# A change to a kernel

A Trainium2 kernel in raw Bass. Each change is traced through the code before it is run; then its result is given, and at the end why.

## The inputs

From the reference program:

~~~python
kernel_name = 'mk_sandwich_d1_jaxref_r8_5bbef2'
~~~

The reference program's inputs, by name, type and shape:

~~~text
L0_attn_hidden_states: float32 [1, 1024, 512]
L0_attn_in_proj_w: float32 [18560, 512]
L0_attn_conv_w: float32 [10240, 1, 4]
L0_attn_conv_b: float32 [10240]
L0_attn_dt_bias: float32 [128]
L0_attn_A_log: float32 [128]
L0_attn_D: float32 [128]
L0_attn_norm_weight: float32 [8192]
L0_attn_out_proj_w: float32 [512, 8192]
L0_ffn_W_gate: float32 [1376, 512]
L0_ffn_W_up: float32 [1376, 512]
L0_ffn_W_down: float32 [512, 1376]
~~~

## The kernel

This version passes the check below. Parts that the changes do not touch are left out, as marked.

~~~python
from contextlib import ExitStack
import concourse.bass as bass
from concourse import mybir
F32 = mybir.dt.float32
F32R = mybir.dt.float32r
BF16 = mybir.dt.bfloat16
ALU = mybir.AluOpType
ACT = mybir.ActivationFunctionType
P = 128
L = 1024
NC = L // P
HID = 512
# ... lines 13 to 15 left out
G = 8
TAPS = 4
UP = 4
# ... lines 19 to 21 left out
BANK = 512
EPS = 1e-5
DFF = 1376
FT = -(-DFF // P)
KR = 24
KS = KR + 12
def wait(eng, sem, value):
    if isinstance(value, int) and value <= 0:
        return
    eng.wait_ge(sem, value)
# ... lines 32 to 36 left out
        last = pe.matmul(out, w_lo[:, w], x_hi[:, kc, cols], start=False, stop=(kc == KC - 1))
# ... lines 38 to 42 left out
def build(nc, x, w_bcdt, w_main, w_ffn, w_down, bc_par, conv_par, norm_w, dt_bias, a_log,
          ident_c, tri_c, after_c, ones_c, rows_c, out):
    ctx = ExitStack()
    with ctx:
# ... lines 47 to 51 left out
        psum = ctx.enter_context(nc.psum_tensor("psum", [P, 8 * BANK], F32))
        def banks(b, n=1):
            return psum[:, b * BANK:(b + n) * BANK]
        xT_hi = sb("xT_hi", [P, KC, L], F32R)
        xT_lo = sb("xT_lo", [P, KC, L], F32R)
        acc = sb("acc", [P, NC, HID], F32)
# ... lines 58 to 83 left out
        f_bn, f_st, f_var, f_rstd, f_n1, f_add, f_xn = (
            sem("f_" + n) for n in ("bn", "st", "var", "rstd", "n1", "add", "xn"))
# ... lines 86 to 90 left out
def row_stats(dve, src, stats, mv, tiles, s_bn, s_st, count):
    for t in tiles:
        last = dve.bn_stats(stats[:, t, :], src(t))
    last.then_inc(s_bn, 1)
    dve.wait_ge(s_bn, count)
    for t in tiles:
        last = dve.bn_aggr(mv[:, t, :], stats[:, t, :])
    last.then_inc(s_st, 1)
def row_deviation(act, mv, rstd, eps_t, tiles, s_st, s_var, count):
    ts = slice(tiles[0], tiles[-1] + 1)
    act.wait_ge(s_st, count)
    act.activation(rstd[:, ts], mv[:, ts, 1], ACT.Sqrt, bias=eps_t[:, :]).then_inc(s_var, 1)
def normalise(dve, dst, src, mv, rstd, tiles, s_var, s_rstd, count, s_done):
    ts = slice(tiles[0], tiles[-1] + 1)
# ... lines 105 to 107 left out
    for t in tiles:
        dve.tensor_scalar(dst(t), src(t), mv[:, t, 0:1], rstd[:, t:t + 1], ALU.subtract, ALU.mult)\
# ... lines 110 to 117 left out
        last = pe.transpose(banks(4 + t % 4)[:, kc * P:(kc + 1) * P], src[:, t, kc * P:(kc + 1) * P], ident[:, :])
    last.then_inc(s_xt, 1)
def rows_hi(act, t, xT_hi, banks, s_xt, s_xh):
    act.wait_ge(s_xt, t + 1)
    act.activation(xT_hi[:, :, t * P:(t + 1) * P], banks(4 + t % 4).rearrange("p (k t) -> p k t", k=KC),
                   ACT.Copy).then_inc(s_xh, 1)
def rows_lo(dve, t, xT_hi, xT_lo, banks, s_xh, s_xl):
    dve.wait_ge(s_xh, t + 1)
    dve.tensor_tensor(xT_lo[:, :, t * P:(t + 1) * P], banks(4 + t % 4).rearrange("p (k t) -> p k t", k=KC),
                      xT_hi[:, :, t * P:(t + 1) * P].bitcast(F32), ALU.subtract).then_inc(s_xl, 1)
class Between:
    def __init__(self, a):
        self.acc, self.rows, self.mv, self.rstd, self.stats, self.eps_t = (
            a[n] for n in ("acc", "rows_sb", "mv", "rstd", "stats", "eps_t"))
        self.xT_hi, self.xT_lo, self.banks, self.ident = (a[n] for n in ("xT_hi", "xT_lo", "banks", "ident"))
        self.x, self.bn, self.st, self.var, self.rs, self.n1, self.added, self.xn = (
            a["f_" + n] for n in ("x", "bn", "st", "var", "rstd", "n1", "add", "xn"))
        self.xt, self.xh, self.xl = a["f_xt"], a["f_xh"], a["f_xl"]
    @staticmethod
    def count(norm, p):
        return 4 * (p // 2) + 2 * norm + p % 2 + 1
    def block_tile(self, t):
        return self.acc[:, t, :]
    def rows_tile(self, t):
        return self.rows[:, t, :]
    def vector_norm0(self, dve, half):
        pairs = (2 * half, 2 * half + 1)
        for p in pairs:
            row_stats(dve, self.block_tile, self.stats, self.mv, pair(p), self.bn, self.st, self.count(0, p))
        for p in pairs:
            normalise(dve, self.block_tile, self.block_tile, self.mv, self.rstd, pair(p), self.var, self.rs,
                      self.count(0, p), self.n1)
    def vector_norm1(self, dve, half):
        pairs = (2 * half, 2 * half + 1)
        for p in pairs:
            dve.wait_ge(self.added, p + 1)
            row_stats(dve, self.block_tile, self.stats, self.mv, pair(p), self.bn, self.st, self.count(1, p))
# ... lines 155 to 160 stand in the diff
        for p in (2 * half, 2 * half + 1):
            pool.wait_ge(self.x[p], 16)
            pool.wait_ge(self.n1, 2 * p + 2)
# ... lines 164 to 174 stand in the diff
        for t in range(4 * half, 4 * half + 4):
            transpose_rows(pe, t, self.rows, self.banks, self.ident, self.xn, self.xl, self.xt)
def ffn_split_hi(act, a, n, s_mm):
    act.wait_ge(a["f_raw"][n % 4], 16 * (n // 4 + 1))
    wait(act, s_mm, n - 1)
    act.activation(a["w_hi"][n % 2][:, :], a["w_raw"][n % 4][:, :], ACT.Copy).then_inc(a["f_hi"], 1)
def ffn_split_lo(dve, a, n):
    dve.wait_ge(a["f_hi"], n + 1)
    dve.tensor_tensor(a["w_lo"][n % 2][:, :], a["w_raw"][n % 4][:, :], a["w_hi"][n % 2][:, :].bitcast(F32),
                      ALU.subtract).then_inc(a["f_lo"], 1)
def prologue(nc, a):
    x, w_bcdt = a["x"], a["w_bcdt"]
    bcg_dram, acs_dram, banks, psum = a["bcg_dram"], a["acs_dram"], a["banks"], a["psum"]
    xT_hi, xT_lo, acc, ident, tri, ones = (a[n] for n in ("xT_hi", "xT_lo", "acc", "ident", "tri", "ones"))
    dts_dram, w_main = a["dts_dram"], a["w_main"]
    w_hi, w_lo, w_raw, hb, mv, rstd, eps_t, x_sb, stats = (
        a[n] for n in ("w_hi", "w_lo", "w_raw", "hb", "mv", "rstd", "eps_t", "rows_sb", "stats"))
    sums_mv, sums_st, half_st, rows_f = (a[n] for n in ("sums_mv", "sums_st", "half_st", "rows_f"))
    ctx = ExitStack()
    with ctx:
        def sb(name, shape, dt):
            return ctx.enter_context(nc.sbuf_tensor(name, shape, dt))
        def sem(name):
            return ctx.enter_context(nc.semaphore("p_" + name))
        xn = sb("pxn", [P, NC, HID], F32)
        after = sb("pafter", [P, P], F32)
        bias = sb("pbias", [P, 1], F32)
        alog_b = sb("palog", [P, HEADS], F32)
        zr = sb("pzr", [P, L], F32)
        e = sb("pe_", [P, L], F32)
        w1 = sb("pw1", [P, L], F32)
        ln = sb("pln", [P, L], F32)
        d = sb("pd", [P, L], F32)
        m0 = sb("pm0", [P, L], F32)
# ... lines 209 to 223 left out
        s_hi, s_lo, s_mm = sem("hi"), sem("lo"), sem("mm")
# ... lines 225 to 236 left out
        with nc.Block() as block:
            @block.sync
            def _(sp):
# ... lines 240 to 267 left out
                def group(g, tiles, before):
                    if tiles:
                        sp.wait_ge(s_lo, 2 * g + 3)
                        sp.dma_start(w_raw[0][:, :], w_bcdt[2 * g + 4]).then_inc(s_raw[0], 16)
                    if tiles == 2:
                        sp.wait_ge(s_lo, 2 * g + 4)
                        sp.dma_start(w_raw[1][:, :], w_bcdt[2 * g + 5]).then_inc(s_raw[1], 16)
                    if not tiles:
# ... lines 276 to 278 left out
                    if tiles:
# ... lines 280 to 286 left out
                    if tiles:
# ... lines 288 to 332 left out
            def split_hi(act, n, slot, raw_count):
                wait(act, s_raw[slot], 16 * raw_count)
                wait(act, s_mm, n - 1)
                act.activation(w_hi[slot][:, :], w_raw[slot][:, :], ACT.Copy).then_inc(s_hi, 1)
            def next_hi(act, n):
                act.wait_ge(a["hs_raw"][n], 16)
                act.wait_ge(s_mm, 2 * G + 1)
                act.activation(w_hi[n][:, :], w_raw[n][:, :], ACT.Copy).then_inc(a["hs_hi"], 1)
            def next_lo(dve, n):
                dve.wait_ge(a["hs_hi"], n + 1)
                dve.tensor_tensor(w_lo[n][:, :], w_raw[n][:, :], w_hi[n][:, :].bitcast(F32),
                                  ALU.subtract).then_inc(a["hs_lo"], 1)
            def split_lo(dve, n, slot):
                dve.wait_ge(s_hi, n + 1)
                dve.tensor_tensor(w_lo[slot][:, :], w_raw[slot][:, :], w_hi[slot][:, :].bitcast(F32),
                                  ALU.subtract).then_inc(s_lo, 1)
            @block.scalar
            def _(act):
# ... lines 351 to 361 left out
                split_hi(act, 0, 0, 1)
                high(1)
                split_hi(act, 1, 1, 1)
# ... lines 365 to 368 left out
                act.wait_ge(s_mm, 1)
# ... lines 370 to 372 left out
                split_hi(act, 2, 0, 2)
                act.wait_ge(s_soft, 2)
                act.activation(ln[:, :], w1[:, :], ACT.Ln).then_inc(s_act, 1)
                def dt_rows():
                    act.wait_ge(s_dtt, 1)
                    act.activation(dt_t[:, :, :], banks(0, 2).rearrange("p (c h) -> p c h", h=HEADS), ACT.Copy)\
                       .then_inc(s_dtv, 1)
                def decays():
# ... lines 381 to 388 left out
                    act.activation(part[0][:, :], banks(2, 2), ACT.Copy).then_inc(s_parta, 1)
                def last_tr():
                    act.wait_ge(s_tr, G)
                    act.wait_ge(s_stb, 16 * (G - 1))
                    act.activation(b_st[:, :, :], TR.rearrange("p (c n) -> p c n", n=P), ACT.Copy)\
                       .then_inc(s_tev, 1)
                def group(g, more, before, with_decays=False):
                    if before:
                        split_hi(act, 2 * g + 2, 0, g + 2)
                    for k in range(2):
                        m = 2 * g + k
                        act.wait_ge(s_mm, m + 2)
                        if k and not more:
                            next_hi(act, 0)
                        if not k and more:
                            split_hi(act, 2 * g + 3, 1, g + 2)
# ... lines 405 to 417 left out
                        if not k and before:
                            act.wait_ge(s_tr, g)
                            wait(act, s_stb, 16 * (g - 1))
                            act.activation(b_st[:, :, :], TR.rearrange("p (c n) -> p c n", n=P), ACT.Copy)\
# ... lines 422 to 436 left out
            def _(dve):
# ... lines 438 to 458 left out
                split_lo(dve, 0, 0)
                low(1)
                norm(3)
                split_lo(dve, 1, 1)
# ... lines 463 to 465 left out
                dve.wait_ge(s_mm, 1)
# ... lines 467 to 475 left out
                split_lo(dve, 2, 0)
                step(dve.tensor_scalar(d[:, :], w1[:, :], 1.0, None, ALU.subtract))
                step(dve.tensor_scalar(m0[:, :], d[:, :], 0.0, None, ALU.is_equal))
                step(dve.tensor_tensor(d[:, :], d[:, :], m0[:, :], ALU.add))
                def invert(h):
                    cols = slice(h * BANK, (h + 1) * BANK)
# ... lines 482 to 487 left out
                def cumulate():
                    a_dt()
                    dve.wait_ge(s_parta, 1)
                    dve.tensor_tensor(rest[:, :], banks(2, 2), part[0][:, :], ALU.subtract).then_inc(s_keep, 1)
                def tables():
# ... lines 493 to 497 left out
                    dve.tensor_tensor(part[2][:, :], rest[:, :], part[1][:, :], ALU.subtract).then_inc(s_keep, 1)
# ... lines 499 to 503 left out
                def group(g, more, before, chores=(None, None, None)):
                    if before:
                        split_lo(dve, 2 * g + 2, 0)
                    for k in range(2):
                        m = 2 * g + k
                        if not k and more:
                            split_lo(dve, 2 * g + 3, 1)
# ... lines 511 to 526 left out
                def mask_products(g):
                    dve.wait_ge(s_gm, g + 1)
                    wait(dve, s_stg, 16 * g)
# ... lines 530 to 547 left out
            def _(pe):
                pe.wait_ge(s_const, 16)
                def dt_half(h):
                    pe.wait_ge(s_xl, 4 * h + 4)
                    return project(pe, banks(h), w_hi[0], w_lo[0], xT_hi, xT_lo, slice(h * BANK, (h + 1) * BANK))
# ... lines 553 to 560 left out
                dt_half(1).then_inc(s_mm, 1)
# ... lines 562 to 567 left out
                def cumulate():
# ... lines 569 to 572 left out
                    for n in range(2):
                        last = pe.matmul(banks(2 + n), ones[:, :], fl[:, n * BANK:(n + 1) * BANK],
                                         start=True, stop=True)
                    last.then_inc(s_cum, 1)
                    for n in range(2):
                        last = pe.matmul(banks(n), after[:, :], fl[:, n * BANK:(n + 1) * BANK],
# ... lines 579 to 585 left out
                def proj(g, k):
                    n = 2 * g + k + 1
                    pe.wait_ge(s_lo, n + 1)
                    wait(pe, s_cv, 2 * g + k - 1)
                    for h in range(2):
                        last = project(pe, U[k][:, h * BANK:(h + 1) * BANK], w_hi[n0(k)], w_lo[n0(k)],
                                       xT_hi, xT_lo, slice(h * BANK, (h + 1) * BANK))
                    last.then_inc(s_mm, 1)
                def n0(k):
                    return 1 - k
                def transposes(g):
                    pe.wait_ge(s_silu, 2 * g + 1)
                    wait(pe, s_tev, g)
# ... lines 599 to 606 left out
                def b_c(g):
                    pe.wait_ge(s_silu, 2 * g + 2)
                    wait(pe, s_gmv, g)
# ... lines 610 to 618 left out
                def next_tile(n):
                    pe.wait_ge(a["hs_lo"], n + 1)
                    pe.wait_ge(s_cv, 2 * G - 1 + n)
                    for h in range(2):
                        last = project(pe, U[n][:, h * BANK:(h + 1) * BANK], w_hi[n], w_lo[n],
                                       xT_hi, xT_lo, slice(h * BANK, (h + 1) * BANK))
# ... lines 625 to 645 left out
def heads(nc, a):
# ... lines 647 to 649 left out
    x, hst, between = a["x"], a["rows_sb"], Between(a)
    xT_hi, xT_lo, acc, ident, ones = (a[n] for n in ("xT_hi", "xT_lo", "acc", "ident", "ones"))
    w_hi, w_lo, w_raw, hb, eps_t = (a[n] for n in ("w_hi", "w_lo", "w_raw", "hb", "eps_t"))
    ctx = ExitStack()
    with ctx:
# ... lines 655 to 671 left out
        g_hi = [sb(f"g_hi{s}", [P, BANK], F32R) for s in range(2)]
        g_lo = [sb(f"g_lo{s}", [P, BANK], F32R) for s in range(2)]
# ... lines 674 to 677 left out
        s_hi, s_lo, s_mm = a["hs_hi"], a["hs_lo"], a["hs_mm"]
# ... lines 679 to 687 left out
        s_ghi, s_glo, s_rp, s_rv, s_rq, s_rr, s_acc = (
# ... lines 689 to 696 left out
        AHEAD = 6
# ... lines 698 to 714 left out
        with nc.Block() as block:
            @block.sync
            def _(sp):
                def load_w(J, n):
                    src = n if n < 2 * UT else 2 * UT + (n - 2 * UT) % G
                    wait(sp, s_lo, JW * J + n - 3)
                    sp.dma_start(w_raw[n % 4][:, :], w_main[J, src]).then_inc(s_raw[n % 4], 16)
                def load_bcg(J, q, c):
                    wait(sp, s_yd, done8(J, q, max(c - 1, 0)))
                    sp.dma_start(bcg[c % 2][:, :, :, :], bcg_dram[c, :, UP * q:UP * q + UP, :, :])\
                      .then_inc(s_bcg[c % 2], 16)
                def unit(J, q):
                    first = UT * q
                    sp.wait_ge(a["s_pat"], 3)
                    wait(sp, s_yd, done8(J, q, 0))
# ... lines 730 to 745 left out
                def norm_group(J, loaded):
                    if not loaded:
                        for n in range(UP):
                            load_w(J, n)
                        wait(sp, s_skip, 8 * J)
                        sp.dma_start(cpar[:, :, :], a["conv_par"][J]).then_inc(s_cpar, 16)
                    wait(sp, s_yd, done8(J, 0, 0))
                    sp.dma_start(dts[:, :, :, :], dts_dram[J]).then_inc(s_dts, 16)
                    wait(sp, s_lo, JW * J)
# ... lines 755 to 765 left out
            def split_hi(act, J, n):
                s = n % 2
                act.wait_ge(s_raw[n % 4], 16 * (JW // 4) * J + 16 * (n // 4 + 1))
                wait(act, s_mm, JW * J + n - 1)
                if n < 2 * UT:
                    ins = act.activation(w_hi[s][:, :], w_raw[n % 4][:, :], ACT.Copy)
                else:
                    i = (n - 2 * UT) % G
                    ins = act.activation(w_hi[s][:, :], w_raw[n % 4][:, :], ACT.Copy, scale=nwt[:, i:i + 1])
                ins.then_inc(s_hi, 1)
            def split_lo(dve, J, n):
                s = n % 2
                dve.wait_ge(s_hi, JW * J + n + 1)
                if n < 2 * UT:
                    ins = dve.tensor_tensor(w_lo[s][:, :], w_raw[n % 4][:, :], w_hi[s][:, :].bitcast(F32),
                                            ALU.subtract)
                else:
                    i = (n - 2 * UT) % G
                    ins = dve.scalar_tensor_tensor(w_lo[s][:, :], w_raw[n % 4][:, :], nwt[:, i:i + 1],
                                                   w_hi[s][:, :].bitcast(F32), ALU.mult, ALU.subtract)
                ins.then_inc(s_lo, 1)
            @block.scalar
            def _(act):
                def evacuate(J, q, i):
                    act.wait_ge(s_tr, tile4(J, q, i) + 1)
                    if i == 0:
                        wait(act, s_xdt, done8(J, q, 0))
                        wait(act, s_xdec, done7(J, q, 0))
                    act.activation(hst[:, :, i * P:(i + 1) * P], TR.rearrange("p (c n) -> p c n", n=P), ACT.Copy)\
                       .then_inc(s_tev, 1)
                def abs_sums(J, q, c):
                    act.wait_ge(s_d, done8(J, q, c) + 1)
                    act.activation(D, D, ACT.Abs).then_inc(s_dabs, 1)
                def exp_sums(J, q, c):
                    wait(act, s_yd, done8(J, q, max(c - 1, 0)))
# ... lines 801 to 803 left out
                    if c:
                        wait(act, s_t1, done7(J, q, max(c - 2, 0)))
                        act.wait_ge(s_e, done7(J, q, c))
                        act.activation(edec[c % 2][:, :], EB, ACT.Exp).then_inc(s_eexp, 1)
                def evacuate_gate(J, q, j):
                    i = j // 2
                    if j % 2:
                        act.wait_ge(s_mm, JW * J + UT * q + UP + i + 1)
                    else:
                        act.wait_ge(s_g, tile4(J, q, i) + 1)
                        wait(act, s_sa, summed(J, 0, i) if q else 7 * J)
                        if q and i == 0:
                            act.wait_ge(s_xg, tile4(J, 0, 0) + 1)
                    act.activation(gate[:, i, (j % 2) * BANK:(j % 2 + 1) * BANK], GATE[j % 2], ACT.Copy)\
                       .then_inc(s_gev, 1)
                def gate_silu(J, q, i):
                    act.activation(gate[:, i, :], gate[:, i, :], ACT.Silu).then_inc(s_gs, 1)
                def square(J, q, i):
                    act.wait_ge(s_xg, tile4(J, q, i) + 1)
                    if q == 0 and i == 0:
                        wait(act, s_rp, J)
                        dst = sq_acc[:, :]
                    else:
                        dst = gate[:, i, :]
                    act.activation(dst, hsc[:, 4 * q + i, :], ACT.Square).then_inc(s_sq, 1)
                def unit(J, q, started):
                    first = UT * q
                    if q == 0:
                        if not started:
                            split_hi(act, J, 0)
                            split_hi(act, J, 1)
                        act.wait_ge(s_cpar, 16 * J + 16)
                    for i in range(UP):
                        m = tile4(J, q, i)
                        act.wait_ge(s_mm, JW * J + first + i + 1)
                        wait(act, s_tr, m - 1 if i >= 2 else tile4(J, q, 0))
                        wait(act, s_skip, m - 1 if i >= 2 else tile4(J, q, 0))
                        if i or not started:
                            act.activation(hb[i % 2][:, :], U[i % 2], ACT.Identity,
                                           bias=cpar[:, 4 * q + i, TAPS:TAPS + 1],
                                           scale=cpar[:, 4 * q + i, TAPS - 1:TAPS]).then_inc(s_tap, 1)
                        if i >= 2:
                            evacuate(J, q, i - 2)
                        split_hi(act, J, first + i + 2)
                        if q and i >= 2:
                            square(J, 0, i - 2)
                        if q:
                            if i == 0:
                                act.wait_ge(s_gev, done8(J, q, 0))
                                gate_silu(J, 0, 0)
# ... lines 854 to 863 stand in the diff
                    evacuate(J, q, UP - 1)
                    exp_sums(J, q, 0)
                    evacuate_gate(J, q, 1)
                    split_hi(act, J, first + UP + 2)
                    evacuate_gate(J, q, 2)
                    if q:
                        square(J, 0, UP - 2)
                        square(J, 0, UP - 1)
                    for c in range(NC):
                        if c + 1 < NC:
                            abs_sums(J, q, c + 1)
                            exp_sums(J, q, c + 1)
                        if c in FOLLOW:
                            evacuate_gate(J, q, FOLLOW[c])
                        if c in SPLIT:
                            if q and c == 4:
                                act.wait_ge(s_nwt, 16 * J + 16)
                            split_hi(act, J, first + UP + 3 + SPLIT[c])
                        if q and c in (5, 6):
                            product_hi(J, c - 5)
                def product_hi(J, k):
                    half, i = divmod(k, G)
                    wait(act, s_mm, JW * J + (2 * UT if k >= 2 else 0) + k - 1)
                    act.wait_ge(s_xg, tile4(J, 0, max(i, UP - 1)) + 1)
                    act.activation(g_hi[k % 2][:, :], hsc[:, i, half * BANK:(half + 1) * BANK], ACT.Copy)\
                       .then_inc(s_ghi, 1)
                def norm_group(J, started):
                    unit(J, 0, started)
                    unit(J, 1, False)
                    for k in range(-1, 2 * G):
                        if 2 <= k + 1 < 2 * G:
                            split_hi(act, J, 2 * UT + k + 1)
                            product_hi(J, k + 1)
                        if k == -1:
# ... lines 898 to 915 stand in the diff
                    if c == 0:
                        dve.wait_ge(s_tev, tile4(J, q, UP))
                        dve.wait_ge(s_dts, 16 * J + 16)
                    wait(dve, s_yd, done8(J, q, max(c - 1, 0)))
                    dve.tensor_tensor(pairs(xdt[c % 2][:, :]), pairs(hst[:, c, :]), by_head(0, c, q),
                                      ALU.mult).then_inc(s_xdt, 1)
                def decay_products(J, q, c):
                    dve.wait_ge(s_dexp, done8(J, q, c) + 1)
                    dve.wait_ge(s_bcg[c % 2], 16 * (8 * J + 4 * q + c // 2 + 1))
                    v = m_t[c % 2][:, :, :].rearrange("p r (i l) -> p r i l", i=UP)
                    dve.tensor_tensor(v, v, bcg[c % 2][:, :, 2, :].unsqueeze(1).to_broadcast([P, 2, UP, P]),
                                      ALU.mult).then_inc(s_m, 1)
                def gate_y(J, q, i):
                    if i == 0:
                        dve.wait_ge(s_y1, done8(J, q, NC))
                        dve.wait_ge(s_y2, done7(J, q, NC - 1))
# ... lines 932 to 944 stand in the diff
                        m = tile4(J, q, i)
                        dve.wait_ge(s_tap, m + 1)
                        for s in range(1, TAPS):
                            if started and not i:
                                break
                            dve.scalar_tensor_tensor(hb[i % 2][:, s:], U[i % 2][:, :L - s],
                                                     cpar[:, 4 * q + i, TAPS - 1 - s:TAPS - s],
                                                     hb[i % 2][:, s:], ALU.mult, ALU.add)\
                               .then_inc(s_taps[s - 1], 1)
                            if s < TAPS - 1:
                                dve.wait_ge(s_taps[s - 1], m + 1)
                        split_lo(dve, J, first + i + 2)
                        if q:
                            gate_y(J, 0, i)
                    scale_dt(J, q, 0)
                    decay_products(J, q, 0)
                    split_lo(dve, J, first + UP + 2)
                    dve.wait_ge(s_skip, tile4(J, q, UP))
                    for c in range(NC):
                        y = hsc[:, 4 * q:4 * q + UP, tok(c)]
                        if c + 1 < NC:
                            scale_dt(J, q, c + 1)
                        if c:
                            dve.wait_ge(s_yo, done7(J, q, c))
                            dve.wait_ge(s_eexp, done7(J, q, c))
                            wait(dve, s_y2, done7(J, q, c - 1))
                            dve.tensor_tensor(y_off[:, :], YO, edec[c % 2][:, :], ALU.mult).then_inc(s_t1, 1)
                        if c < NC - 1:
                            dve.wait_ge(s_s, done7(J, q, c + 1))
                            if c:
                                dve.wait_ge(s_carry, done6(J, q, c))
                                ins = dve.tensor_tensor(state[(c + 1) % 2][:, :], carried[:, :], ST, ALU.add)
                            else:
                                ins = dve.tensor_copy(state[1][:, :], ST)
# ... lines 979 to 985 left out
                            dve.wait_ge(s_y1, done8(J, q, c) + 1)
                            dve.wait_ge(s_t1, done7(J, q, c))
                            dve.tensor_tensor(y, y, y_off[:, :].rearrange("p (i l) -> p i l", i=UP), ALU.add)\
                               .then_inc(s_y2, 1)
                        if c in SPLIT:
                            split_lo(dve, J, first + UP + 3 + SPLIT[c])
                        if q and c in (5, 6):
                            product_lo(J, c - 5)
                def product_lo(J, k):
                    half, i = divmod(k, G)
                    dve.wait_ge(s_ghi, 16 * J + k + 1)
                    dve.tensor_tensor(g_lo[k % 2][:, :], hsc[:, i, half * BANK:(half + 1) * BANK],
                                      g_hi[k % 2][:, :].bitcast(F32), ALU.subtract).then_inc(s_glo, 1)
                def norm_group(J, started):
                    if not started:
                        split_lo(dve, J, 0)
                        split_lo(dve, J, 1)
                    if not started:
                        add_rows(J - 1, 1)
                    unit(J, 0, started)
                    unit(J, 1, False)
                    for k in range(-1, 2 * G):
                        if 2 <= k + 1 < 2 * G:
                            split_lo(dve, J, 2 * UT + k + 1)
                            product_lo(J, k + 1)
                        if 0 <= k + 1 < UP:
                            gate_y(J, 1, k + 1)
                        if k == AHEAD + 1:
                            dve.wait_ge(s_rp, J + 1)
                            dve.tensor_scalar(rs[:, :], banks(0)[:, 0:NC], 1.0 / (G * P), EPS,
                                              ALU.mult, ALU.add).then_inc(s_rv, 1)
                        if k == AHEAD + 4:
                            dve.wait_ge(s_rq, J + 1)
# ... lines 1019 to 1033 stand in the diff
                    if c == 0:
                        pool.wait_ge(s_tev, tile4(J, q, UP))
                        pool.wait_ge(s_dts, 16 * J + 16)
                    wait(pool, s_s, done7(J, q, max(c - 1, 0)))
                    pool.tensor_tensor(pairs(xdec[c % 2][:, :]), pairs(hst[:, c, :]), by_head(1, c, q),
                                       ALU.mult).then_inc(s_xdec, 1)
                def add_squares(J, q, i):
                    pool.wait_ge(s_sq, tile4(J, q, i) + 1)
                    wait(pool, s_sa, summed(J, q, i) - 1)
                    pool.tensor_tensor(sq_acc[:, :], sq_acc[:, :], gate[:, i, :], ALU.add).then_inc(s_sa, 1)
                def unit(J, q):
                    for i in range(UP):
                        if q and i == 3:
                            add_squares(J, 0, 1)
                        pool.wait_ge(s_silu, tile4(J, q, i) + 1)
                        if i == 0 and q == 0:
                            wait(pool, s_glo, 16 * J)
                        pool.tensor_tensor(hsc[:, 4 * q + i, :], hb[i % 2][:, :],
                                           cpar[:, 4 * q + i, TAPS + 1:TAPS + 2].to_broadcast([P, L]),
                                           ALU.mult).then_inc(s_skip, 1)
                    scale_decay(J, q, 0)
                    for c in range(NC - 1):
                        if c + 1 < NC - 1:
                            scale_decay(J, q, c + 1)
                        if q and c < 2:
                            add_squares(J, 0, c + 2)
                        if c:
                            pool.wait_ge(s_state, done7(J, q, c))
                            pool.tensor_tensor(pairs(carried[:, :]), pairs(state[c % 2][:, :]),
                                               by_head(2, c, q), ALU.mult).then_inc(s_carry, 1)
                def norm_group(J):
                    unit(J, 0)
                    unit(J, 1)
                    for i in range(UP):
# ... lines 1068 to 1077 left out
                between.gpsimd(pool, 0)
            @block.tensor
            def _(pe):
                def transposes(J, q, i):
# ... lines 1082 to 1085 left out
                    elif q == 0:
                        wait(pe, s_acc, 2 * J)
# ... lines 1088 to 1098 left out
                def sum_starts(J, q, c):
                    wait(pe, s_eexp, done7(J, q, c - 1))
                    pe.matmul(EB, half_st[:, :], sums_mv[:, :, tok(c)], start=True, stop=True).then_inc(s_e, 1)
                def hs_tile(J, q, i):
# ... lines 1103 to 1105 left out
                    elif q == 0:
                        wait(pe, s_acc, 2 * J - 1)
# ... lines 1108 to 1113 left out
                    for h in range(2):
                        last = project(pe, U[i % 2][:, h * BANK:(h + 1) * BANK], w_hi[n % 2], w_lo[n % 2],
                                       xT_hi, xT_lo, slice(h * BANK, (h + 1) * BANK))
                    last.then_inc(s_mm, 1)
                def gate_half(J, q, j):
# ... lines 1119 to 1122 left out
                    last = project(pe, GATE[s], w_hi[n % 2], w_lo[n % 2], xT_hi, xT_lo,
                                   slice(s * BANK, (s + 1) * BANK))
                    last.then_inc(s_mm if s else s_g, 1)
                def unit(J, q, started):
                    for i in range(UP):
# ... lines 1128 to 1131 left out
                        if i == 2:
                            pe.wait_ge(s_sums, 16 * 7 * (2 * J + q + 1))
                            wait(pe, s_dexp, done8(J, q, 0))
                            if q == 0:
                                wait(pe, s_acc, 2 * J)
# ... lines 1137 to 1143 left out
                    for c in range(NC):
                        b, s = bcg[c % 2], c % 2
                        pe.wait_ge(s_bcg[s], 16 * (8 * J + 4 * q + c // 2 + 1))
                        if c:
                            pe.wait_ge(s_state, done7(J, q, c))
                            wait(pe, s_t1, done7(J, q, c - 1))
# ... lines 1150 to 1177 left out
                def norm_group(J, started):
# ... lines 1179 to 1182 left out
                    for k in range(2 * G):
                        half, i = divmod(k, G)
# ... lines 1185 to 1187 left out
                        pe.wait_ge(s_glo, 16 * J + k + 1)
                        pe.wait_ge(s_lo, JW * J + 2 * UT + k + 1)
                        for t in range(4):
                            if k == 0 and t == 3:
                                pe.wait_ge(s_y1, done8(J, 1, NC))
                            last = out_rows(pe, banks(4 - 4 * half + t), g_hi[k % 2], g_lo[k % 2],
                                            w_hi[k % 2], w_lo[k % 2], tok(t), i == 0, i == G - 1)
                        last.then_inc(s_mm, 1)
                        if k == AHEAD:
# ... lines 1197 to 1206 left out
                pe.wait_ge(s_acc, 2 * G - 1)
                between.tensor(pe, 0)
def ffn(nc, a):
    w_ffn, w_down, out, banks = a["w_ffn"], a["w_down"], a["out"], a["banks"]
    xT_hi, xT_lo, acc, rows_sb = (a[n] for n in ("xT_hi", "xT_lo", "acc", "rows_sb"))
    w_hi, w_lo, w_raw, hb, mv, rstd, eps_t, stats = (
        a[n] for n in ("w_hi", "w_lo", "w_raw", "hb", "mv", "rstd", "eps_t", "stats"))
    between = Between(a)
    s_raw, s_lo, s_xl = a["f_raw"], a["f_lo"], a["f_xl"]
    ctx = ExitStack()
    with ctx:
        def sb(name, shape, dt):
            return ctx.enter_context(nc.sbuf_tensor(name, shape, dt))
        def sem(name):
            return ctx.enter_context(nc.semaphore("f_" + name))
        h_ff = sb("h_ff", [P, FT, L], F32)
        g_hi = [sb(f"fg_hi{s}", [P, BANK], F32R) for s in range(2)]
        g_lo = [sb(f"fg_lo{s}", [P, BANK], F32R) for s in range(2)]
        s_mm, s_silu, s_h, s_ghi, s_glo = (sem(n) for n in ("mm", "silu", "h", "ghi", "glo"))
        s_fin, s_obn, s_ost, s_ovar, s_orstd, s_on, s_sum, s_out = (
            sem(n) for n in ("fin", "obn", "ost", "ovar", "orstd", "on", "sum", "out"))
        NT = 2 * FT
        NW = NT + 2 * FT
        LAST = [[0, 1, 2, 3], [4], [5], [6], [7]]
        with nc.Block() as block:
            @block.sync
            def _(sp):
                for n in range(4, NW):
                    sp.wait_ge(s_lo, n - 3)
                    src = w_ffn[n] if n < NT else w_down[(n - NT) % FT]
                    sp.dma_start(w_raw[n % 4][:, :], src).then_inc(s_raw[n % 4], 16)
                for t in range(NC):
                    sp.wait_ge(s_sum, t + 1)
                    sp.dma_start(out[t * P:(t + 1) * P, :], rows_sb[:, t, :]).then_inc(s_out, 16)
                sp.wait_ge(s_out, 16 * NC)
            @block.gpsimd
            def _(pool):
                between.gpsimd(pool, 1)
            @block.scalar
            def _(act):
                def split_hi(n):
                    if n < NW:
# ... lines 1249 to 1269 stand in the diff
                    deviation(j)
            @block.vector
            def _(dve):
                def split_lo(n):
                    if n < NW:
                        ffn_split_lo(dve, a, n)
                def row_bank(t):
                    return banks(4 - 4 * (t // 4) + t % 4)
                def rows_tile(t):
                    return rows_sb[:, t, :]
                def last_stats(j):
                    if 1 <= j <= 3:
                        dve.wait_ge(s_fin, j)
                    else:
                        dve.wait_ge(s_mm, NT + (FT if j == 0 else 2 * FT))
                    row_stats(dve, row_bank, stats, mv, LAST[j], s_obn, s_ost, j + 1)
                def last_norm(j):
                    normalise(dve, rows_tile, row_bank, mv, rstd, LAST[j], s_ovar, s_orstd, j + 1, s_on)
                    for t in LAST[j]:
                        dve.wait_ge(s_on, t + 1)
                        dve.tensor_tensor(rows_sb[:, t, :], rows_sb[:, t, :], acc[:, t, :], ALU.add)\
# ... lines 1291 to 1310 stand in the diff
                        last_norm(0)
                last_stats(1)
                for j in range(2, 5):
                    last_stats(j)
                    last_norm(j - 1)
                last_norm(4)
            @block.tensor
            def _(pe):
                def tile_half(n, h):
                    return project(pe, banks(4 * (n // 2 % 2) + 2 * (n % 2) + h), w_hi[n % 2], w_lo[n % 2],
                                   xT_hi, xT_lo, slice(h * BANK, (h + 1) * BANK))
                pe.wait_ge(s_lo, 2)
                for k in range(2):
                    tile_half(k, 0)
                between.tensor(pe, 1)
                pe.wait_ge(s_xl, NC)
                for k in range(2):
                    tile_half(k, 1).then_inc(s_mm, 1)
                for n in range(2, NT):
                    pe.wait_ge(s_lo, n + 1)
# ... lines 1331 to 1339 stand in the diff
                        last = out_rows(pe, banks(4 - 4 * half + t), g_hi[k % 2], g_lo[k % 2], w_hi[k % 2],
                                        w_lo[k % 2], slice(t * P, (t + 1) * P), f == 0, f == FT - 1)
                        if k == 2 * FT - 1 and t < 3:
                            last.then_inc(s_fin, 1)
                    last.then_inc(s_mm, 1)
def kernel(**inputs):
    import numpy as np
    import concourse.bacc as bacc
    from concourse.bass_utils import run_bass_kernel_spmd
    a = {k.split("_", 1)[1]: np.asarray(v) for k, v in inputs.items()}
    inter, hid = HEADS * HD, HID
    wi = a["attn_in_proj_w"]
    def pairs_first(v):
        v = v.reshape((G, 2, 2, UP, HD) + v.shape[1:])
        v = v.transpose((0, 2, 3, 1, 4) + tuple(range(5, v.ndim)))
        return v.reshape((G, 2, UP, P) + v.shape[5:])
    def tiles(w):
        n = w.shape[0]
        return np.ascontiguousarray(w.reshape(n, P, KC, P).transpose(0, 3, 2, 1).reshape(n, P, KC * P))
    gate, hs, bc, dt = np.split(wi, [inter, 2 * inter, 2 * inter + 2 * G * P])
    bc = bc.reshape(2, G, P, hid).transpose(1, 0, 2, 3).reshape(2 * G, P, hid)
    w_bcdt = tiles(np.concatenate([dt[None], bc]))
    hs_t = tiles(pairs_first(hs).reshape(-1, P, hid)).reshape(G, 2, UP, P, KC * P)
    gate_t = tiles(pairs_first(gate).reshape(-1, P, hid)).reshape(G, 2, UP, P, KC * P)
    wo = pairs_first(np.ascontiguousarray(a["attn_out_proj_w"].T)).reshape(G, 1, 2 * UP, P, hid)
    w_main = np.concatenate([np.concatenate([hs_t, gate_t], 2).reshape(G, 2 * UT, P, hid), wo[:, 0]], 1)
    def channels(v):
        b = v[inter:].reshape(2, G, P, -1).swapaxes(0, 1).reshape(2 * G, P, -1)
        return b, pairs_first(v[:inter]).reshape(G, 2 * UP, P, -1).swapaxes(1, 2)
    bc_par, hs_par = channels(np.concatenate([a["attn_conv_w"].reshape(-1, TAPS), a["attn_conv_b"][:, None]], 1))
    d_par = pairs_first(np.repeat(a["attn_D"], HD)).reshape(G, 2 * UP, P, 1).swapaxes(1, 2)
    pad = FT * P - DFF
    wg = np.pad(a["ffn_W_gate"], ((0, pad), (0, 0))).reshape(FT, P, hid)
    wu = np.pad(a["ffn_W_up"], ((0, pad), (0, 0))).reshape(FT, P, hid)
    w_ffn = tiles(np.stack([wg, wu], 1).reshape(2 * FT, P, hid))
    w_down = np.ascontiguousarray(np.pad(a["ffn_W_down"].T, ((0, pad), (0, 0))).reshape(FT, P, hid))
# ... lines 1376 to 1403 left out
~~~

## The check

Each version is built for the chip and then run in the instruction-level simulator with its race detector on. The run must end, and the outputs must be finite and agree with the reference within bounds. A version can fail by a data race, a semaphore race, a deadlock, NaN or inf, wrong values, a read of memory that it has not written, or a refusal by the build. The simulator fills memory that was never written with NaN and refuses most reads of bytes that still belong to an earlier tile.

## Change 1, to the kernel above

~~~diff
--- before.py
+++ after.py
@@ -155,6 +155,7 @@
         for p in pairs:
             normalise(dve, self.rows_tile, self.block_tile, self.mv, self.rstd, pair(p), self.var, self.rs,
                       self.count(1, p), self.xn)
+    def vector_low(self, dve, half):
         for t in range(4 * half, 4 * half + 4):
             rows_lo(dve, t, self.xT_hi, self.xT_lo, self.banks, self.xh, self.xl)
     def gpsimd(self, pool, half):
@@ -164,11 +165,12 @@
             for t in pair(p):
                 last = pool.tensor_tensor(self.acc[:, t, :], self.acc[:, t, :], self.rows[:, t, :], ALU.add)
             last.then_inc(self.added, 1)
-    def scalar(self, act, half):
+    def scalar_deviations(self, act, half):
         for norm in range(2):
             for p in (2 * half, 2 * half + 1):
                 row_deviation(act, self.mv, self.rstd, self.eps_t, pair(p), self.st, self.var,
                               self.count(norm, p))
+    def scalar_high(self, act, half):
         for t in range(4 * half, 4 * half + 4):
             rows_hi(act, t, self.xT_hi, self.banks, self.xt, self.xh)
     def tensor(self, pe, half):
@@ -854,10 +856,9 @@
                             if i + 1 < UP:
                                 gate_silu(J, 0, i + 1)
                         if i == UP - 1:
+                            abs_sums(J, q, 0)
                             evacuate_gate(J, q, 0)
                             evacuate(J, q, i - 1)
-                        if i == UP - 1:
-                            abs_sums(J, q, 0)
                         act.wait_ge(s_cv, m + 1)
                         act.activation(hb[i % 2][:, :], hb[i % 2][:, :], ACT.Silu).then_inc(s_silu, 1)
                     act.activation(warm[:, :], eps_t[:, :], ACT.Exp)
@@ -898,18 +899,19 @@
                             act.wait_ge(s_gev, done8(J, 1, NC))
                         if 0 <= k + 1 < UP:
                             gate_silu(J, 1, k + 1)
-                        if 0 <= k < UP:
-                            square(J, 1, k)
+                        if 0 <= k - 1 < UP:
+                            square(J, 1, k - 1)
                         if k == AHEAD + 2:
                             act.wait_ge(s_rv, J + 1)
                             act.activation(rs[:, :], rs[:, :], ACT.Sqrt).then_inc(s_rq, 1)
                 norm_group(0, True)
                 with act.Fori(1, G) as J:
                     norm_group(J, False)
-                between.scalar(act, 0)
+                between.scalar_deviations(act, 0)
                 for n in range(2):
                     act.wait_ge(s_mm, JW * G - 1 + n)
                     ffn_split_hi(act, a, n, None)
+                between.scalar_high(act, 0)
             @block.vector
             def _(dve):
                 def scale_dt(J, q, c):
@@ -932,13 +934,14 @@
                     dve.wait_ge(s_gs, tile4(J, q, i) + 1)
                     y = hsc[:, 4 * q + i, :]
                     dve.tensor_tensor(y, y, gate[:, i, :], ALU.mult).then_inc(s_xg, 1)
-                def add_rows(J, half):
+                def add_rows(J, half, tiles=range(4)):
                     dve.wait_ge(s_mm, JW * J + 2 * UT + G * (half + 1))
-                    for t in range(4):
+                    for t in tiles:
                         row = 4 * half + t
                         last = dve.scalar_tensor_tensor(acc[:, row, :], banks(4 - 4 * half + t), rs[:, row:row + 1],
                                                         acc[:, row, :], ALU.mult, ALU.add)
-                    last.then_inc(s_acc, 1)
+                    if 3 in tiles:
+                        last.then_inc(s_acc, 1)
                 def unit(J, q, started):
                     first = UT * q
                     for i in range(UP):
@@ -1019,15 +1022,18 @@
                             dve.reciprocal(rs[:, :], rs[:, :]).then_inc(s_rr, 1)
                         if k == AHEAD + 5:
                             dve.wait_ge(s_rr, J + 1)
-                            add_rows(J, 0)
+                        if AHEAD + 5 <= k <= AHEAD + 8:
+                            add_rows(J, 0, [k - AHEAD - 5])
                 norm_group(0, True)
                 with dve.Fori(1, G) as J:
                     norm_group(J, False)
+                dve.wait_ge(s_acc, 2 * G - 1)
                 between.vector_norm0(dve, 0)
+                between.vector_norm1(dve, 0)
                 add_rows(G - 1, 1)
-                between.vector_norm1(dve, 0)
                 for n in range(2):
                     ffn_split_lo(dve, a, n)
+                between.vector_low(dve, 0)
             @block.gpsimd
             def _(pool):
                 def scale_decay(J, q, c):
@@ -1249,21 +1255,26 @@
                         ffn_split_hi(act, a, n, s_mm)
                 def deviation(j):
                     row_deviation(act, mv, rstd, eps_t, LAST[j], s_ost, s_ovar, j + 1)
-                between.scalar(act, 1)
+                between.scalar_deviations(act, 1)
+                between.scalar_high(act, 1)
+                def product_hi(k):
+                    half, f = divmod(k, FT)
+                    wait(act, s_mm, NT + k - 1 if k >= 2 else 0)
+                    act.wait_ge(s_h, f + 1)
+                    act.activation(g_hi[k % 2][:, :], h_ff[:, f, half * BANK:(half + 1) * BANK], ACT.Copy)\
+                       .then_inc(s_ghi, 1)
                 for f in range(FT):
+                    if f == FT - 1:
+                        product_hi(0)
+                        product_hi(1)
                     act.wait_ge(s_mm, 2 * f + 1)
                     split_hi(2 * f + 2)
                     wait(act, s_h, f - 1)
                     act.activation(hb[f % 2][:, :], banks(4 * (f % 2), 2), ACT.Silu).then_inc(s_silu, 1)
                     split_hi(2 * f + 3)
-                for k in range(2 * FT):
-                    half, f = divmod(k, FT)
-                    if k >= 2:
-                        split_hi(NT + k)
-                    wait(act, s_mm, NT + k - 1 if k >= 2 else 0)
-                    act.wait_ge(s_h, f + 1)
-                    act.activation(g_hi[k % 2][:, :], h_ff[:, f, half * BANK:(half + 1) * BANK], ACT.Copy)\
-                       .then_inc(s_ghi, 1)
+                for k in range(2, 2 * FT):
+                    split_hi(NT + k)
+                    product_hi(k)
                     if k == FT + 3:
                         deviation(0)
                 for j in range(1, 5):
@@ -1291,20 +1302,25 @@
                            .then_inc(s_sum, 1)
                 between.vector_norm0(dve, 1)
                 between.vector_norm1(dve, 1)
+                between.vector_low(dve, 1)
+                def product_lo(k):
+                    half, f = divmod(k, FT)
+                    dve.wait_ge(s_ghi, k + 1)
+                    dve.tensor_tensor(g_lo[k % 2][:, :], h_ff[:, f, half * BANK:(half + 1) * BANK],
+                                      g_hi[k % 2][:, :].bitcast(F32), ALU.subtract).then_inc(s_glo, 1)
                 for f in range(FT):
+                    if f == FT - 1:
+                        product_lo(0)
+                        product_lo(1)
                     split_lo(2 * f + 2)
                     split_lo(2 * f + 3)
                     dve.wait_ge(s_silu, f + 1)
                     dve.wait_ge(s_mm, 2 * f + 2)
                     dve.tensor_tensor(h_ff[:, f, :], hb[f % 2][:, :], banks(4 * (f % 2) + 2, 2), ALU.mult)\
                        .then_inc(s_h, 1)
-                for k in range(2 * FT):
-                    half, f = divmod(k, FT)
-                    if k >= 2:
-                        split_lo(NT + k)
-                    dve.wait_ge(s_ghi, k + 1)
-                    dve.tensor_tensor(g_lo[k % 2][:, :], h_ff[:, f, half * BANK:(half + 1) * BANK],
-                                      g_hi[k % 2][:, :].bitcast(F32), ALU.subtract).then_inc(s_glo, 1)
+                for k in range(2, 2 * FT):
+                    split_lo(NT + k)
+                    product_lo(k)
                     if k == FT + 2:
                         last_stats(0)
                     if k == FT + 4:
@@ -1331,9 +1347,10 @@
                     wait(pe, s_h, n // 2 - 1)
                     tile_half(n, 0)
                     tile_half(n, 1).then_inc(s_mm, 1)
-                pe.wait_ge(s_h, FT)
                 for k in range(2 * FT):
                     half, f = divmod(k, FT)
+                    if f == 0:
+                        pe.wait_ge(s_h, FT - 1 + half)
                     pe.wait_ge(s_glo, k + 1)
                     pe.wait_ge(s_lo, NT + k + 1)
                     for t in range(4):
~~~

### Trace

1. The hunks, in order.
 - `Between`: `vector_low` and `scalar_high` are split off from `vector_norm1` and `scalar`.
 - ACT `unit`: `abs_sums(J,q,0)` moves ahead of `evacuate_gate` and `evacuate` (s_d, s_dabs).
 - ACT `norm_group`: `square(J,1,·)` runs one trip later (s_sq, gate).
 - ACT tail: deviations, two ffn splits, then `scalar_high`.
 - DVE `add_rows`: takes a tile list; s_acc is incremented only with tile 3.
 - DVE loop: half 0 is spread over k = 11..14 (banks 4..7, acc rows 0..3).
 - DVE tail: wait s_acc 15, norm0, norm1, `add_rows(7,1)`, splits, low.
 - ffn ACT and DVE: products 0 and 1 move inside trip f = 10.
 - ffn PE: `wait_ge(s_h, FT)` becomes `FT - 1 + half` at f == 0.

2. `abs_sums`: can ACT now stall before something PE needs first? At i = 3 ACT waits s_d before `evacuate_gate(0)` and `evacuate(2)`. PE's printed waits for the sums stand under `if i == 2` (s_sums, s_dexp, s_acc 2J). s_dexp there asks only for the previous unit's total, and s_acc 2J comes from `add_rows(J-1,1)`, which DVE issues before `unit(J,0)`. The D matmul itself is in the omitted lines; its guards belong to i = 2, ahead of anything that needs tev of tile 2. No printed line makes a cycle.

3. Late squares. Trips k = 1..4 issue squares 0..3; each waits s_xg for its own tile, and order and count of s_sq stay. Could PE's sum at k = AHEAD = 6 starve? ACT reaches k = 4 after `product_hi(5)`, which of PE's matmuls needs no later one than that of k = 3. PE k = 3 needs nothing from the squares. The sum gets its operands, and Sqrt at k = 8 still comes after.

4. Spread `add_rows(J,0,...)`. k = 11 gives tile 0, k = 14 gives tile 3; k runs to 15, so all four are issued. The wait on s_mm is JW*J+2*UT+8, half 0 complete. During k = 8..15 PE writes `banks(4 - 4*half + t)` = banks 0..3 while DVE reads 4..7, so no bank conflict. s_acc rises to 2J+1 on tile 3. DVE is strict FIFO by the Trainium skill's PSUM page, so that increment also covers tiles 0..2. Does a PE wait for 2J+1 block `product_lo(15)`? That product is issued at DVE k = 14 before the add, and the next group's hs tile waits `2*J - 1` with J+1 only after PE's product loop. `rs` is not rewritten until the next group's k = 7. s_rr is waited for at k = 11 and holds for the later trips.

5. DVE tail. s_acc after J = 7 half 0 is 15 = 2*G-1, met without `add_rows(7,1)`. It orders the tile-3 add before bn_stats of row 3, and the add is recent now: the Vector page warns that DRAIN does not make a same-engine read-after-write safe.
 norm0 uses counts 1, 2; Pool waits n1 = 2, 4 and adds x; norm1 waits added 1, 2 and uses counts 3, 4. ACT's `scalar_deviations(0)` walks 1, 2, 3, 4 in the same order. mv of pair 0 is overwritten for norm1 only after DVE waited for ACT's var of norm0. The x load's guard is in the omitted gpsimd lines; nothing printed ties it to s_acc 16.

6. Does postponing `add_rows(7,1)` clash? It reads banks 0..3 and acc rows 4..7. PE then runs `between.tensor(pe,0)` into banks 4..7, and Pool touches rows 0..3. Disjoint. PE waits only 15, so no cycle.

7. Splits before `rows_hi` and `rows_lo`. ACT waits s_mm 255 and 256 (JW*G-1+n), so w slots 0 and 1 are released; DVE's w_lo writes follow f_hi 1 and 2. PE supplies final matmuls before the transposes. ACT high waits xt, PE waits xn from norm1, DVE low waits xh. The chain runs one way. The transposes t = 0..3 use four distinct banks.

8. Block boundary. ffn PE begins with `pe.wait_ge(s_lo, 2)` and reads xT for tokens 0..511. Formerly f_lo = 2 came after `rows_lo` on DVE; now it comes before, so this wait alone does not cover xT_lo; nor, being PE's wait, does it order ffn's first bn_stats of acc rows 4..7 on DVE after `add_rows(7,1)`. Is something else ordering them? The two halves are separate `nc.Block()`s. The passing code shows SBUF re-allocated between phases, which likely rests on ordering at block ends. Those reads then rest on the end of the heads block. The Trainium skill does not say how a block ends; the kernel's structure supports it. This is the remaining doubt.

9. ffn products, FT = 11, NT = 22. At f = 10 ACT does `product_hi(0)` (s_h 1) and `product_hi(1)` (s_h 2), both already reached since f = 9 waited s_h 8. DVE's `product_lo(0)` and `(1)` wait ghi 1 and 2, which need nothing DVE issues later. ACT then waits s_mm 21, splits 22, waits s_h 9, does Silu to 11, and splits 23 on s_mm 22. PE tile 21 waits s_h 9 and f_lo 22, both present. No cycle.
 k = 2: `split_hi(24)` waits s_mm 23, which PE's k = 0 supplies from glo 1 and f_lo 23. PE k = 1 needs f_lo 24 from `split_lo(23)`, issued in f = 10. `product_hi(2)` waits s_mm 23, so g slot 0 is free. k = 10 waits s_h 11. Last k = 21: s_mm 42, s_h 11. Every split 24..43 is issued once.

10. ffn PE banks. k = 0 writes banks 4..7 after s_h 10. That means the f = 9 product has been read from banks 6, 7, and its Silu from 4, 5. f = 10 reads banks 0..3 meanwhile: different banks. k = 11 writes 0..3 after s_h 11, when those reads are over. The PSUM page's rule of separation by bank is kept. s_mm is still incremented by PE alone, in the same order, and `last_stats(0)` waits 33.

11. Weighed together: no certain fault on any schedule. The riskiest new accesses are PE's early read of xT and the DVE read of acc rows 4..7 across the block end, closed by the end of the heads block. In PSUM the riskiest is the early out-projection, closed by `pe.wait_ge(s_h, FT - 1 + half)`. Values are unchanged. The forecast is a pass.

Verdict before the run: it passes the check (chance of passing: 85 in 100).

### Result

The version passed the check.

## Why change 1 passed

A near version failed with a data race:

~~~text
RaceCondition: Single-core race (core 0)
READ(acc) without proper synchronization with prior op WRITE(acc) which is DVE instruction #1553, but this READ is only synchronized with DVE instructions through #1552.
Prior Instruction I-3676 : DVE TensorScalarPtr wait:S[h_mm]>=R[DVE_tmp_3624] out=[dt.float32@acc_set+512:[[4096, 128], [1, 512]]] in=[dt.float32@psum_set+2560:[[4096, 128], [1, 512]], dt.float32@rs_set+1:[[8, 128], [1, 1]], dt.float32@acc_set+512:[[4096, 128], [1, 512]]] op0=AluOpType.mult reverse0=False op1=AluOpType.add reverse1=False apply_transpose=False is_tensor_scalar_addr=False is_scalar_tensor_tensor=True is_tensor_tensor_scan=False negate_second_output=False 
[cut]
~~~

From that version to this one:

~~~diff
--- before.py
+++ after.py
@@ -1028,4 +1028,5 @@
                 with dve.Fori(1, G) as J:
                     norm_group(J, False)
+                dve.wait_ge(s_acc, 2 * G - 1)
                 between.vector_norm0(dve, 0)
                 between.vector_norm1(dve, 0)
~~~

The easiest place to break is the row sums of half 0. `if AHEAD + 5 <= k <= AHEAD + 8` spreads them over trips k = 11 to 14, and `between.vector_norm0(dve, 0)` reads the same acc rows straight after the loop. The added `dve.wait_ge(s_acc, 2 * G - 1)` is 15, which only tile 3 of J = 7 supplies, and that add is issued after those of tiles 0 to 2.

Without that line the near version failed. The write it names, I-3676, has `acc_set+512`, `psum_set+2560` and `rs_set+1`: row 1, bank 5, so `add_rows(J, 0, [1])` at k = 12. The READ is cut off; likely it is the `bn_stats` of row 1 in `vector_norm0`.

"Only through #1552" fits the other waits. The last `product_lo(15)`, at k = 14, waits for ACT's `product_hi(15)`. That waits for the matmul of k = 13, which waited for `product_lo(13)`, the DVE operation just before the add of row 1. So at that read row 0 was covered and rows 1 to 3 were not.

In the old kernel all four adds stood at k = 11, before `product_lo(13)`, so the same chain covered them.

The deciding rule, which the message shows at work on this read: even within DVE the checker wants the earlier write covered, by a semaphore path or an explicit drain. The Trainium skill's VectorE page likewise says the DRAIN after every DVE op does not make a same-engine read after write safe.

The trace in hindsight. The forecast was right. Step 5 decided it: 15 is reached without `add_rows(7,1)`, and the wait orders the adds before `bn_stats`. It names only row 3; the near run shows row 1 exposed, and the step does not explain that `product_lo(13)` had covered the old placement. Step 4's "covers tiles 0..2" is inferred from FIFO order, which the simulator accepted.



Step 2 rested on left-out PE lines, step 3 partly on the left-out sum, step 5 on the left-out x load and on waits inside `normalise`. Step 8 guessed that the end of the heads block orders PE's early xT read and ffn's reads of acc rows 4 to 7; the pass settles that for the simulator only. Chip behaviour: not run.

To carry over. When an accumulation is spread over later loop trips, check for each moved write whether a semaphore path still reaches its next reader, or an explicit drain stands between, even on the same engine; a chain through other engines may cover only the writes issued before a certain operation.
